# A change to a kernel

A Trainium2 kernel in raw Bass. Each change is traced through the code before it is run; then its result is given, and at the end why.

## The inputs

From the reference program:

~~~python
kernel_name = 'mk_adj_ffn_d2_adj_r2_f5fae4'
~~~

The reference program's inputs, by name, type and shape:

~~~text
x: float32 [1354, 256]
adj: float32 [1354, 1354]
L0_gnn_W: float32 [256]
L0_ffn_ln1_g: float32 [256]
L0_ffn_ln1_b: float32 [256]
L0_ffn_ln2_g: float32 [256]
L0_ffn_ln2_b: float32 [256]
L0_ffn_wq: float32 [256, 256]
L0_ffn_bq: float32 [256]
L0_ffn_wk: float32 [256, 256]
L0_ffn_bk: float32 [256]
L0_ffn_wv: float32 [256, 256]
L0_ffn_bv: float32 [256]
L0_ffn_wo: float32 [256, 256]
L0_ffn_bo: float32 [256]
L0_ffn_router_w: float32 [256, 8]
L0_ffn_router_b: float32 [8]
L0_ffn_w1: float32 [8, 256, 1024]
L0_ffn_b1: float32 [8, 1024]
L0_ffn_w2: float32 [8, 1024, 256]
L0_ffn_b2: float32 [8, 256]
L1_gnn_W: float32 [256, 256]
L1_gnn_attn_l: float32 [256, 1]
L1_gnn_attn_r: float32 [256, 1]
L1_ffn_Wg: float32 [256, 8]
L1_ffn_bg: float32 [8]
L1_ffn_W1: float32 [8, 256, 1024]
L1_ffn_b1: float32 [8, 1024]
L1_ffn_W2: float32 [8, 1024, 256]
L1_ffn_b2: float32 [8, 256]
~~~

## The kernel

This version passes the check below. Parts that the changes do not touch are left out, as marked.

~~~python
from contextlib import ExitStack
import numpy as np
import concourse.bass as bass
from concourse import mybir
F32 = mybir.dt.float32
F32R = mybir.dt.float32r
BF16 = mybir.dt.bfloat16
I32 = mybir.dt.int32
ALU = mybir.AluOpType
ACT = mybir.ActivationFunctionType
AX_X = mybir.AxisListType.X
P = 128
N = 1354
D = 256
DT = D // P
T = -(-N // P)
NP = T * P
LAST = N - (T - 1) * P
H = 8
DK = D // H
QC = 452
QB = 4
# ... lines 23 to 25 left out
NC4 = NP // QB
# ... lines 27 to 56 left out
SCALE = float(1.0 / np.sqrt(np.float32(DK)))
# ... lines 58 to 68 left out
X_PARTS = ((0, 4), (4, 8), (8, T))
C_ID = 0
# ... lines 71 to 103 left out
def build_program(nc, a, out):
    with ExitStack() as ctx:
# ... lines 106 to 116 left out
        x_res = place("x_res", [T, D])
# ... lines 118 to 136 left out
        stats = place("stats", [T, 6])
# ... lines 138 to 185 left out
        v_st = [place(f"v_st{i}", [T, 2 * DK]) for i in range(2)]
# ... lines 187 to 191 left out
        hid_hi = place("hid_hi", [T, D], F32R)
# ... lines 193 to 249 left out
        ident = const[:, C_ID:C_ID + P]
# ... lines 251 to 303 left out
        ps = ctx.enter_context(nc.psum_tensor("ps", [P, 8, 512], F32))
# ... lines 305 to 326 left out
        s_x = [sem(f"x_loaded{n}") for n in range(len(X_PARTS))]
        s_const = sem("const_loaded")
# ... lines 329 to 342 left out
        s_g0_row = sem("graph0_row_done")
        s_x1 = sem("x1_ready")
        s_stat = sem("x1_moments_ready")
# ... lines 346 to 352 left out
        s_qk_out = [sem(f"qk_written{i}") for i in range(3)]
# ... lines 354 to 454 left out
        qk_chunks = [(hi_d, lo_d, mt, c) for mt in range(DT) for hi_d, lo_d in ((q_hi_d, q_lo_d), (k_hi_d, k_lo_d))
                     for c in range(QB)]
        HALF = len(qk_chunks) // 2
        def qk_bank(n):
            return n if n < HALF else 3 + (n - HALF) % 5
        def qk_pieces(n):
            hi_d, lo_d, mt, c = qk_chunks[n]
            if hi_d is q_hi_d or c < QB - 1:
# ... lines 463 to 469 left out
        W1 = slice(0, DT * F)
        W2 = slice(DT * F, B1AT)
# ... lines 472 to 479 left out
        block = ctx.enter_context(nc.Block())
        GROUPS = [range(third * T + sum(PARTS[:n]), third * T + sum(PARTS[:n + 1]))
                  for third in range(H * THIRDS) for n in range(len(PARTS))]
        TURN = [(h + 1) * CHUNKS + h + min(4 if h else 2, (H - 1 - h) * CHUNKS) for h in range(H)]
        SLOTS = H * CHUNKS + H
        def chunk_of(slot):
            return divmod(slot - sum(at < slot for at in TURN), CHUNKS)
        FILL = TURN[0] + 7
        BESIDE = 4
        AHEAD = 14
        def slots_by(phase):
            return min(SLOTS, FILL + -(-SLOTS * (phase + 1) // len(GROUPS)) + min(phase + 1, AHEAD))
        YT_AT = 3
        @block.sync
        def _(sp):
            for n, (lo, hi) in enumerate(X_PARTS):
                sp.dma_start(x_res[:, lo:hi, :], a["x"][lo * P:hi * P, :].rearrange("(t p) d -> p t d", p=P)).then_inc(s_x[n], 16)
            sp.dma_start(const[:, :], a["const"]).then_inc(s_const, 16)
            sp.dma_start(rows[:, :, :].rearrange("p a d -> p (a d)"),
                         a["rows"].partition_broadcast(P)).then_inc(s_const, 16)
            adj = a["adj_t"].rearrange("(t p) n -> t p n", p=P)
            for j in range(3):
                sp.dma_start(adj0[j][:, :], adj[j]).then_inc(s_adj0[j], 16)
            for name, dst in (("vecs", vecs[:, :]), ("w_attn", w_attn[:, :, :, :]), ("w_graph", w_graph[:, :, 0:D]),
                              ("w_graph_t", w_graph_t[:, :, :]), ("attn_lr", attn_lr[:, :, :]),
                              ("w_router", w_router[:, :, :, :]), ("b2_l1", b2_l1[:, :])):
                sp.dma_start(dst, a[name]).then_inc(s_wts, 16)
            sp.dma_start(b1_l1[:, :, :], a["w_l1"][:, :, B1AT:W1COLS]).then_inc(s_wts, 16)
            def load_row(slots, loaded, readers, j, k):
                sp.wait_ge(readers, j - 2)
                sp.dma_start(slots[k][:, :], adj[j]).then_inc(loaded[k], 16)
            for j in range(3, T):
                load_row(adj0, s_adj0, s_alo, j, j % 3)
            sp.wait_ge(s_zero, 1)
            sp.dma_start(x0_d[0:P, :], zeros[:, 0:D]).then_inc(s_zfill, 16)
            sp.dma_start(x1_d[0:P, :], zeros[:, :]).then_inc(s_zfill, 16)
            sp.wait_ge(s_g0_row, ROWS0_DONE)
            for e in range(2):
                sp.dma_start(w_l0[e][:, :], a["w_l0"][e]).then_inc(s_w0[e], 16)
            def store_qk(n):
                hi_d, lo_d, mt, c = qk_chunks[n]
                there = (slice(mt * P, mt * P + P), slice(c * NC4, c * NC4 + NC4))
                sp.wait_ge(s_qk_hi, n + 1)
                sp.dma_start(hi_d[there], proj_hi[n % 3].bitcast(F32)[:, :]).then_inc(s_qk_out[n % 3], 16)
                sp.wait_ge(s_qk_lo, n + 1)
                sp.dma_start(lo_d[there], proj_lo[n % 3].bitcast(F32)[:, :]).then_inc(s_qk_out[n % 3], 16)
# ... lines 526 to 538 stand in the diff
                sp.dma_start(v_st[k][:, :, 0:DK], v_all[:, :, h * DK:(h + 1) * DK]).then_inc(s_v_st[k], 16)
            def load_max(h):
# ... lines 541 to 547 stand in the diff
            load_values(1, 1)
            for n in range(HALF, 2 * HALF):
                store_qk(n)
            load_max(0)
            load_stack(2)
            def store_third(h, third):
                rows_at = slice((h % 4) * DK, (h % 4 + 1) * DK)
                cols = slice(third * QC, (third + 1) * QC)
                n = h * THIRDS + third
                if n == 0:
                    sp.wait_ge(s_pad, 1)
                sp.wait_ge(s_cr, PRIMED + n + 1)
                for b, dst in enumerate((ctx_even, den_even, ctx_odd, den_odd)):
                    sp.dma_start(dst[rows_at, h // 4, cols],
                                 ctx_raw[n % 2][b * DK:(b + 1) * DK, :]).then_inc(s_cout[n % 2], 16)
            for h in range(H):
                if h >= 1:
                    if h + 2 < H:
                        if h + 2 == H // 2:
                            stored(2 * HALF)
                        sp.wait_ge(s_s2, h * UNITS)
                        load_stack(h + 2)
                    store_third(h - 1, 2)
                    if h + 1 < H:
                        load_values((h + 1) % 2, h + 1)
                store_third(h, 0)
                if h + 1 < H:
                    load_max(h + 1)
                if h + 1 < H:
                    store_third(h, 1)
            sp.wait_ge(s_norm_act, normed_act(3))
            sp.dma_start(x0_d[P:P + NP, :].rearrange("(t p) d -> p t d", p=P), nat[:, :, :]).then_inc(s_rows0, 16)
            def experts(i, last):
                for k in range(2):
                    e = i * 2 + k
                    if not last:
                        sp.wait_ge(s_w1lo, e + 1)
                        sp.wait_ge(s_w2lo, e + 1)
                        sp.dma_start(w_l0[k][:, :], a["w_l0"][bass.ds(e + 2, 1), :, :]
                                     .rearrange("a p n -> p (a n)")).then_inc(s_w0[k], 16)
                    sp.wait_ge(s_yo, PRIMED + e + 1)
                    sp.dma_start(ys0_d[bass.ds(e * CAPP, (CT - 1) * P), :].rearrange("(c p) d -> p c d", p=P),
                                 y0[k][:, 0:CT - 1, :]).then_inc(s_ys[k], 16)
                    sp.dma_start(ys0_d[bass.ds(e * CAPP + (CT - 1) * P, CREM), :],
                                 y0[k][0:CREM, CT - 1, :]).then_inc(s_ys[k], 16)
            with sp.Fori(0, E // 2 - 1) as i:
# ... lines 594 to 616 left out
            sp.dma_start(out[0:whole, :].rearrange("(t p) d -> p t d", p=P), x_res[:, 0:T - 1, :]).then_inc(s_sum0, 16)
            sp.dma_start(out[whole:N, :], x_res[0:LAST, T - 1, :]).then_inc(s_sum0, 16)
            sp.wait_ge(s_te, 1)
            sp.wait_ge(s_w1, 32)
            for e in range(RING, E):
                due = sp.value_load(ends_due[0:1, e - RING:e - RING + 1], min_val=PRIMED + 1, max_val=PRIMED + TILES1)
                sp.wait_ge(s_y1_ps, due)
                for c in range(PIECES):
                    cols = slice(c * SLOTCOLS // PIECES, (c + 1) * SLOTCOLS // PIECES)
# ... lines 626 to 629 left out
        def _(pool):
# ... lines 631 to 635 left out
            for k in range(2):
                pool.memset(v_st[k][:, 0:T - 1, DK:2 * DK], 1.0).then_inc(s_vz, 1)
                pool.memset(v_st[k][:, T - 1, DK:2 * DK], 0.0).then_inc(s_vz, 1)
            pool.wait_ge(s_vz, 5)
            for k in range(2):
                pool.memset(v_st[k][0:LAST, T - 1, DK:2 * DK], 1.0).then_inc(s_vz, 1)
            for k in range(3):
                pool.memset(k_st[k].bitcast(F32)[3 * DK:3 * DK + 2, :], 1.0).then_inc(s_kone, 1)
            pool.wait_ge(s_vz, 7)
            pool.wait_ge(s_kone, 3)
            pool.wait_ge(s_const, 32)
            pool.wait_ge(s_wts, WTS)
            pool.tensor_scalar(center[:, 0, :], ident, -1.0 / D, None, ALU.add)
            pool.memset(center[:, 1, :], -1.0 / D)
            pool.memset(head_sums[:, :, 0:P - DK], 0.0)
            for k in range(2):
                pool.tensor_tensor(head_sums[:, k, P - DK:P], ident[:, (1 - k) * DK:(2 - k) * DK],
                                   ident[:, (3 - k) * DK:(4 - k) * DK], ALU.add)
# ... lines 654 to 660 left out
            for n in range(HALF, 2 * HALF):
# ... lines 662 to 680 left out
            for n in range(PARTS1):
# ... lines 682 to 690 left out
                for half in (slice(0, SPLIT // 2), slice(SPLIT // 2, SPLIT)):
# ... lines 692 to 726 left out
                if t >= 3:
                    pool.wait_ge(s_x1_ps, t - 2)
                    pool.wait_ge(s_goal, t - 2)
                pool.indirect_dma_start(
                    out=x1t[t % 3][:, :], out_offset=None, in_=x1_d[:, :],
                    in_offset=bass.IndirectOffsetOnAxis(ap=goal[:, t:t + 1], axis=0),
                    bounds_check=P + NP - 1, oob_is_err=False).then_inc(s_x1l[t % 3], 16)
            pool.wait_ge(s_rows1, 16)
            pool.wait_ge(s_idx, GOALS_READY)
            for t in range(5):
                load_rows1(t)
            pool.wait_ge(s_sum0, 32)
            pool.wait_ge(s_te, 1)
            for t in range(TILES1):
                if t + 5 < TILES1:
                    load_rows1(t + 5)
                pool.wait_ge(s_y1, PRIMED + t + 1)
                if t:
                    pool.wait_ge(s_sum, t * 16)
                pool.indirect_dma_start(
                    out=out[:, :], out_offset=bass.IndirectOffsetOnAxis(ap=out_row[:, t:t + 1], axis=0),
                    in_=y1t[t % 2][:, :], in_offset=None, bounds_check=N - 1, oob_is_err=False,
                    compute_op=ALU.add).then_inc(s_sum, 16)
        @block.scalar
        def _(act):
            def root(k):
                act.wait_ge(s_var, k)
                act.activation(std[:, :], var[:, :], ACT.Sqrt).then_inc(s_std, 1)
            def turned(r, g, b):
                for n in range(3):
                    lo, hi = 4 * n * P, min(4 * n + 4, T) * P
                    act.wait_ge(s_tr, tr_before(r) + 2 * n + 1)
                    if g is None:
                        act.activation(nt[:, 0, lo:hi], ps[:, 2 * n, 0:hi - lo], ACT.Identity).then_inc(s_tr_act, 1)
                    else:
                        act.activation(nt[:, 0, lo:hi], ps[:, 2 * n, 0:hi - lo], ACT.Identity,
                                       bias=vecs[:, b:b + 1], scale=vecs[:, g:g + 1]).then_inc(s_tr_act, 1)
            def normed(k, src, dst):
                act.wait_ge(s_rstd, k)
                for t in range(1, T, 2):
                    act.activation(dst[:, t, :], src[:, t, :], ACT.Identity, bias=shift[:, t:t + 1],
                                   scale=rstd[:, t:t + 1]).then_inc(s_norm_act, 1)
            root(1)
            normed(1, x_res, nat)
            for j in range(T):
                act.wait_ge(s_adj0[j % 3], 16 * (j // 3 + 1))
# ... lines 773 to 778 stand in the diff
            root(3)
            normed(2, x_res, nat)
            act.wait_ge(s_wts, WTS)
            turned(0, V_G1, V_B1)
            def qk_high(n):
                act.wait_ge(s_qk_ps, n + 1)
                if n >= 3:
                    act.wait_ge(s_qk_out[n % 3], 32 * (n // 3))
                for lo, hi, bank in qk_pieces(n):
                    if n >= HALF:
                        act.activation(proj[n % 3][:, lo:hi], ps[:, bank, 0:hi - lo], ACT.Identity, bias=qk_bias(n))
                    last = act.activation(proj_hi[n % 3][:, lo:hi], ps[:, bank, 0:hi - lo], ACT.Identity, bias=qk_bias(n))
                last.then_inc(s_qk_hi, 1)
            for n in range(HALF):
                qk_high(n)
            def exps(g):
                act.wait_ge(s_s2, g + 1)
                if g >= 8:
                    act.wait_ge(s_av, PRIMED + g - 7)
                act.activation(expo[g % 8][:, :], ps[:, 3 + g % 3, 0:QC], ACT.Exp, scale=SCALE).then_inc(s_exp, 1)
            def copy_third(n):
                act.wait_ge(s_av, PRIMED + (n + 1) * T)
                act.wait_ge(s_cout[n % 2], PRIMED + n // 2 * 64)
                act.activation(ctx_raw[n % 2][:, :], ps[:, 6 + n % 2, 0:QC], ACT.Identity).then_inc(s_cr, 1)
            for t in range(T):
                act.activation(u[:, t, :], x_res[:, t, :], ACT.Identity, bias=shift_u[:, t:t + 1],
                               scale=rstd_u[:, t:t + 1]).then_inc(s_u1, 1)
            act.wait_ge(s_ones, 1)
            act.activation(psum_e[:, 0:1], ones[:, 0:1], ACT.Exp).then_inc(s_table, 1)
            for n in range(HALF, 2 * HALF):
                qk_high(n)
            act.wait_ge(s_table, 2)
            for k in range(3):
                act.wait_ge(s_qk_out[k], 32 * len(range(k, 2 * HALF, 3)))
            for j, group in enumerate(GROUPS):
                for g in group:
                    exps(g)
                if j and j % len(PARTS) == 0:
                    copy_third(j // len(PARTS) - 1)
            copy_third(H * THIRDS - 1)
            def weights_high(k, loaded):
                act.wait_ge(s_w0[k], loaded)
                for w in (W1, W2):
                    act.activation(w_hi[k][:, w], w_l0[k][:, w], ACT.Identity).then_inc(s_whi, 1)
            def root_table():
                act.activation(std[:, 0:1], ones[:, 0:1], ACT.Sqrt).then_inc(s_table, 1)
            def raw_copies(r, lo, hi):
                for t in range(lo, hi):
                    act.wait_ge(s_tr, tr_before(r) + t + 1)
                    act.activation(nt[:, :, t * P:(t + 1) * P], ps[:, 4 + t % 2, 0:DT * P].rearrange("p (c n) -> p c n", n=P),
                                   ACT.Identity).then_inc(s_tr_act, 1)
            def normed_all(k, src, dst):
                for t in range(T):
                    act.activation(dst[:, t, :], src[:, t, :], ACT.Identity, bias=shift[:, t:t + 1],
# ... lines 833 to 841 left out
            def rows_out(e, k, written):
                act.wait_ge(s_yo_ps, PRIMED + e + 1)
                act.wait_ge(s_ys[k], PRIMED + written)
                act.activation(y0[k][:, 0:2, :], ps[:, 6, :].rearrange("p (s d) -> p s d", d=D), ACT.Identity)
                act.activation(y0[k][0:CREM, 2, :], ps[0:CREM, 7, 0:D], ACT.Identity).then_inc(s_yo, 1)
            def expert0(i, k, first=False, more=True):
# ... lines 848 to 861 left out
                for c in range(DT):
                    last = act.activation(y0_t[:, c, :], ps[:, 4 + c, 0:CAPP], ACT.Identity, bias=w_l0_b2[k][:, c:c + 1])
# ... lines 864 to 872 left out
            def normed_group(n):
# ... lines 874 to 877 left out
                for t in range(lo + 1, hi, 2):
                    act.activation(nat[:, t, :], x_res[:, t, :], ACT.Identity, bias=shift[:, t:t + 1],
                                   scale=rstd[:, t:t + 1]).then_inc(s_norm_act, 1)
            def turned_group(n):
                lo, hi = ROW_GROUPS[n]
                for c in range(DT):
                    act.wait_ge(s_tr, tr_before(2) + 2 * n + c + 1)
                    act.activation(nt[:, c, lo * P:hi * P], ps[:, TURN_BANKS[n] + c, 0:(hi - lo) * P],
                                   ACT.Identity).then_inc(s_tr_act, 1)
# ... lines 887 to 909 left out
            def positive(j, k):
                act.activation(wgt[k][:, :], pq_rows[:, 0, :], ACT.Identity,
# ... lines 912 to 933 left out
            raw_copies(3, 3, T)
            act.wait_ge(s_table, 4)
            root(8)
            act.wait_ge(s_lg, 2)
            act.activation(probs[:, :, :], lg[:, :, :], ACT.Exp).then_inc(s_pexp, 1)
            normed_all(5, x_res, sent[:, :, 0:D])
            act.wait_ge(s_small, COMB_TURNED)
            for n in range(3):
                lo, hi = 4 * n * P, min(4 * n + 4, T) * P
                last = act.copy(comb_t[:, lo:hi], ps[0:E, n, 0:hi - lo])
            last.then_inc(s_combt, 1)
            act.activation(std[:, 0:1], ones[:, 0:1], ACT.Gelu_apprx_tanh)
            act.wait_ge(s_te, 1)
            def gelu1(t, k, first=False):
                e = act.value_load(tile_expert[0:1, bass.ds(t, 1)], min_val=0, max_val=E - 1)
                act.wait_ge(s_h1t_ps, t + 1)
                if not first:
                    act.wait_ge(s_h1lo, t)
                for f in range(FT):
                    last = act.activation(h1[:, f, :], ps[:, 4 + f // 4, (f % 4) * P:(f % 4 + 1) * P],
                                          ACT.Gelu_apprx_tanh, bias=b1_l1[:, bass.ds(e, 1), f])
                last.then_inc(s_h1f, 1)
                act.wait_ge(s_h1f, t + 1)
                if not first:
                    act.wait_ge(s_y1_ps, PRIMED + t - 1)
                act.activation(h1_hi[k][:, :, :], h1[:, :, :], ACT.Identity).then_inc(s_h1, 1)
            gelu1(0, 0, first=True)
            gelu1(1, 1)
            with act.Fori(1, TILES1 // 2) as i:
                for k in range(2):
                    gelu1(i * 2 + k, k)
            gelu1(TILES1 - 1, 0)
        @block.tensor
        def _(pe):
            def turn(r, k, src=nat):
                for n in range(3):
                    pe.wait_ge(s_norm_dve, normed_dve(k, min(4 * n + 3, T - 1)))
                    pe.wait_ge(s_norm_act, normed_act(k, min(4 * n + 3, T - 1)))
                    for c in range(DT):
                        for t in range(4 * n, min(4 * n + 4, T)):
                            last = pe.transpose(ps[:, 2 * n + c, (t - 4 * n) * P:(t - 4 * n + 1) * P],
                                                src[:, t, c * P:(c + 1) * P], ident)
                        last.then_inc(s_tr, 1)
            def turned(r):
                pe.wait_ge(s_tr_act, tr_act_before(r) + 3)
# ... lines 979 to 990 stand in the diff
                    return pe.matmul(sums0(t), adj_lo[j % 2][:, t * P:(t + 1) * P], hid_hi[:, j, :], start=False,
                                     stop=j == T - 1, skip_group_check=True)
                if j < T - 1:
                    for t in range(T):
                        high(t)
                    pe.wait_ge(s_alo, j + 1)
                    for t in range(T):
                        mm = low(t)
                    mm.then_inc(s_g0_row, 1)
                else:
                    pe.wait_ge(s_alo, j + 1)
                    for t in range(T):
                        high(t)
                        mm = low(t)
                        if t % 2 or t == T - 1:
                            mm.then_inc(s_g0_row, 1)
            pe.wait_ge(s_rparts, 1)
            pe.wait_ge(s_ones, 1)
            for layer, w in enumerate((w_gained[:, :, :], w_router[:, 1, :, :])):
                for c in range(DT):
                    at = (layer * DT + c) * E
                    for kt in range(DT):
                        pe.matmul(ps[:, 7, at:at + E], center[:, 0 if kt == c else 1, :], w[:, kt, :],
                                  start=kt == 0, stop=kt == DT - 1)
            for layer in range(2):
                at = 2 * DT * E + layer * E
                if layer == 0:
                    for kt in range(DT):
                        pe.matmul(ps[:, 7, at:at + E], b2_wide[:, kt, :], w_router[:, 0, kt, :], start=kt == 0, stop=False)
                mm = pe.matmul(ps[:, 7, at:at + E], ones[0:E, :], bias_diag[:, layer, :], start=layer == 1, stop=True)
            mm.then_inc(s_small, 1)
            pe.wait_ge(s_const, 32)
            turn(0, 2)
            turned(0)
            pe.wait_ge(s_wts, WTS)
            pe.wait_ge(s_table, 1)
            def qk_product(n):
                hi_d, lo_d, mt, c = qk_chunks[n]
                w = w_attn[:, 0 if hi_d is q_hi_d else 1, :, :]
                if n >= HALF + 5:
                    pe.wait_ge(s_qk_hi, n - 4)
                for kt in range(DT):
                    mm = pe.matmul(ps[:, qk_bank(n), 0:NC4], w[:, kt, mt * P:(mt + 1) * P],
                                   nt[:, kt, c * NC4:(c + 1) * NC4], start=kt == 0, stop=kt == DT - 1)
                mm.then_inc(s_qk_ps, 1)
            for n in range(HALF):
                qk_product(n)
# ... lines 1038 to 1046 left out
            def fill_slot(i):
                if i >= 3:
                    pe.wait_ge(s_mx, i - 2)
                if i in TURN:
                    pe.wait_ge(s_hl, TURN.index(i) + 1)
                    pe.transpose(ps[0:2 * T, i % 3, 0:P], m_hl.bitcast(F32)[:, :], ident).then_inc(s_s1, 1)
                else:
                    h, n = chunk_of(i)
                    if n == 0:
                        pe.wait_ge(s_stack[h % 3], h // 3 * 96 + 96)
                    pe.matmul(ps[:, i % 3, 0:KC], q_st[h % 3][0:3 * DK, (n // KB) * P:(n // KB + 1) * P],
                              k_st[h % 3][0:3 * DK, (n % KB) * KC:(n % KB + 1) * KC],
                              start=True, stop=True).then_inc(s_s1, 1)
            def scores(g):
                h, m = divmod(g, UNITS)
                third, kt = divmod(m, T)
                if m == 0:
                    pe.wait_ge(s_mload[h % 3], h // 3 * 16 + 16)
                if g >= 3:
                    pe.wait_ge(s_exp, PRIMED + g - 2)
                pe.matmul(ps[:, 3 + g % 3, 0:QC], k_st[h % 3][0:3 * DK + 2, kt * P:(kt + 1) * P],
                          q_st[h % 3][0:3 * DK + 2, third * QC:(third + 1) * QC],
                          start=True, stop=True).then_inc(s_s2, 1)
            def values(g, side, lo, hi):
                h, kt = g // UNITS, g % T
                at = 2 * DK * side
                return pe.matmul(ps[at:at + 2 * DK, 6 + g // T % 2, lo:hi], v_st[h % 2][:, kt, :], expo[g % 8][:, lo:hi],
                                 start=kt < 2, stop=kt == T - 1, skip_group_check=True)
            def group_values(group):
                first = group[0]
                if first % UNITS == 0:
                    pe.wait_ge(s_v_st[first // UNITS % 2], first // UNITS // 2 * 16 + 16)
                if first % T == 0 and first >= 2 * T:
                    pe.wait_ge(s_cr, PRIMED + first // T - 1)
                pe.wait_ge(s_exp, PRIMED + group[-1] + 1)
                for g in group:
                    if g % T == T - 1:
                        values(g, 0, 0, QC // 2)
                        values(g, 1, QC // 2, QC).then_inc(s_av, 1)
                    else:
                        values(g, g % T % 2, 0, QC).then_inc(s_av, 1)
            def last_sums(n):
                pe.wait_ge(s_cr, PRIMED + H * THIRDS - 1 + n)
                if n:
                    pe.wait_ge(s_ctx, 3)
                else:
                    pe.wait_ge(s_mx, SLOTS)
                for k in range(2):
                    mm = pe.matmul(ps[:, LAST_BANKS[n][k], 0:QC], head_sums[:, k, :],
                                   ctx_raw[(H * THIRDS - 2 + n) % 2][:, :], start=True, stop=True)
                mm.then_inc(s_wo, 1)
            pe.wait_ge(s_v, T)
# ... lines 1099 to 1107 stand in the diff
            for g in GROUPS[0]:
                scores(g)
            for j, group in enumerate(GROUPS):
                slots = list(range(slots_by(j - 1) if j else FILL, slots_by(j)))
                for g in GROUPS[j + 1] if j + 1 < len(GROUPS) else ():
                    if slots:
                        fill_slot(slots.pop(0))
                    scores(g)
                for i in slots:
                    fill_slot(i)
                group_values(group)
                if j == len(GROUPS) - len(PARTS):
                    last_sums(0)
            def turn_raw(t, r, src, ready, needed):
                pe.wait_ge(ready, needed)
                if t >= 2:
                    pe.wait_ge(s_tr_act, tr_act_before(r) + t - 1)
                for c in range(DT):
                    mm = pe.transpose(ps[:, 4 + t % 2, c * P:(c + 1) * P], src[:, t, c * P:(c + 1) * P], ident)
                mm.then_inc(s_tr, 1)
            def logits(t, layer, r):
                pe.wait_ge(s_tr_act, tr_act_before(r) + t + 1)
                for kt in range(DT):
                    mm = pe.matmul(ps[:, 6, t * E:(t + 1) * E], nt[:, kt, t * P:(t + 1) * P], router_c[:, layer, kt, :],
                                   start=kt == 0, stop=kt == DT - 1)
                if t == T - 1:
                    mm.then_inc(s_lgt_ps, 1)
            def positions(layer):
                pe.wait_ge(s_mask, 2 * layer + 1)
                pe.matmul(ps[:, 7, 0:T * E], tri_b[:, :], mask_b[:, :, :].rearrange("p t e -> p (t e)"),
                          start=True, stop=False, skip_group_check=True)
                for t in range(T - 1):
                    mm = pe.matmul(ps[:, 7, (t + 1) * E:T * E].rearrange("p (t e) -> p t e", e=E), ones_b[:, :],
                                   mask_b[:, t:t + 1, :].to_broadcast([P, T - 1 - t, E]),
                                   start=False, stop=t == T - 2, skip_group_check=True)
                if layer:
                    for t in range(T):
                        mm = pe.matmul(ps[:, 7, 256:256 + E], ones_b[:, :], mask_b[:, t, :], start=t == 0, stop=t == T - 1,
                                       skip_group_check=True)
                mm.then_inc(s_pos, 1)
            def out_product(t):
                pe.wait_ge(s_ctx, 3 if t == 2 else 2 + min((t * P + P - 1) // QC, THIRDS - 1))
                if t >= 3:
                    pe.wait_ge(s_u2, t - 2)
                for kt in range(DT):
                    mm = pe.matmul(ps[:, OUT_BANKS[t % 3], 0:D], nt[:, kt, t * P:(t + 1) * P], w_attn[:, 3, kt, :],
# ... lines 1154 to 1181 left out
            def exact(out, k, at, hi, lo, first, last):
                w_cols = slice(at, at + P)
# ... lines 1184 to 1186 left out
            def rows_out(e):
                pe.wait_ge(s_yt, PRIMED + e + 1)
                pe.wait_ge(s_yo, PRIMED + e)
                for s in range(CT):
                    w = P if s < CT - 1 else CREM
                    for c in range(DT):
                        mm = pe.transpose(ps[0:w, 6 + s // 2, (s % 2) * D + c * P:(s % 2) * D + (c + 1) * P],
                                          y0_t[:, c, s * P:s * P + w], ident)
# ... lines 1195 to 1231 left out
            def turn_group(n):
# ... lines 1233 to 1237 left out
                for c in range(DT):
                    for t in range(lo, hi):
                        last = pe.transpose(ps[:, TURN_BANKS[n] + c, (t - lo) * P:(t - lo + 1) * P],
                                            nat[:, t, c * P:(c + 1) * P], ident)
# ... lines 1242 to 1280 left out
            def graph1(j, k, first):
                for t in range(GA):
                    mm = pe.matmul(ps[:, t, 0:D + 2], wgt[k][:, t * P:(t + 1) * P],
                                   hg[:, j, :] if first else hg[:, bass.ds(j, 1), :].rearrange("p a d -> p (a d)"),
                                   start=first, stop=False, skip_group_check=True)
# ... lines 1286 to 1303 left out
            for t in range(GA):
                turn_raw(t, 3, x_res, s_xelu, 1)
# ... lines 1306 to 1310 left out
            for t in range(GA, T):
                turn_raw(t, 3, x_res, s_xelu, 2)
# ... lines 1313 to 1317 left out
            for t in range(T):
                mm = pe.transpose(ps[0:E, t // 4, (t % 4) * P:(t % 4 + 1) * P], comb[:, t, :], ident)
# ... lines 1320 to 1328 left out
            for t in range(T):
                if t == PLACES_AT:
                    places()
                pe.matmul(ps[:, B2_BANKS[t], t % 2 * D:(t % 2 + 1) * D], comb_t[:, t * P:(t + 1) * P], b2_l1[:, :],
                          start=t % 2 == 0, stop=t % 2 == 1 or t == T - 1, skip_group_check=True).then_inc(s_b2, 1)
            pe.wait_ge(s_w1, 32)
            pe.wait_ge(s_te, 1)
            def xs1_in(t, k, loaded):
                pe.wait_ge(s_x1l[k], loaded)
                pe.wait_ge(s_x1t, t)
                for c in range(DT):
                    mm = pe.transpose(ps[:, 0, c * P:(c + 1) * P], x1t[k][:, c * P:(c + 1) * P], ident)
# ... lines 1341 to 1356 left out
            def h1_turn(t):
                pe.wait_ge(s_h1pre, t + 1)
                pe.wait_ge(s_h1f, t)
                for f in range(FT):
                    mm = pe.transpose(ps[:, 4 + f // 4, (f % 4) * P:(f % 4 + 1) * P], h1pre[:, f * P:(f + 1) * P], ident)
                mm.then_inc(s_h1t_ps, 1)
            def down1(t, k):
# ... lines 1364 to 1368 left out
                for f in range(FT):
                    at = AT2 + f * 2 * D
                    pe.matmul(ps[:, 6, :], h1_hi[k][:, f, :], part_of(at, 2 * D), start=f == 0, stop=False,
                              skip_group_check=True)
                    mm = pe.matmul(ps[:, 6, 0:D], h1_lo[k][:, f, :], part_of(at, D), start=False, stop=f == FT - 1,
                                   skip_group_check=True)
# ... lines 1375 to 1399 left out
        def _(dve):
# ... lines 1401 to 1412 left out
                return dve.scalar_tensor_tensor(out=out[:, :], in0=mv[:, :, 0], scalar=-1.0, in1=factor[:, :],
                                                op0=ALU.mult, op1=ALU.mult)
            def moments():
                for t in range(T):
                    last = dve.bn_aggr(mv[:, t, :], stats[:, t, :])
                step(last)
            def apply(t, src, dst):
                return dve.tensor_scalar(dst[:, t, :], src[:, t, :], mv[:, t, 0:1], rstd[:, t:t + 1],
                                         ALU.subtract, ALU.mult)
            def normed(src, dst, masked=False):
                moments()
                inverse_root(mv[:, :, 1], rstd)
                minus_mean(rstd, shift).then_inc(s_rstd, 1)
                for t in range(0, T, 2):
                    last = apply(t, src, dst)
                    if masked and t == T - 1:
                        step(last)
                        last = dve.tensor_scalar(dst[:, t, :], dst[:, t, :], valid[:, t:t + 1], None, ALU.mult)
                    last.then_inc(s_norm_dve, 1)
            def turned(r, g, b):
                for n in range(3):
                    lo, hi = 4 * n * P, min(4 * n + 4, T) * P
                    dve.wait_ge(s_tr, tr_before(r) + 2 * n + 2)
                    src = ps[:, 2 * n + 1, 0:hi - lo]
                    if g is None:
                        dve.tensor_copy(nt[:, 1, lo:hi], src).then_inc(s_tr_dve, 1)
                    else:
                        dve.tensor_scalar(nt[:, 1, lo:hi], src, vecs[:, g + 1:g + 2], vecs[:, b + 1:b + 2],
                                          ALU.mult, ALU.add).then_inc(s_tr_dve, 1)
            for n, (lo, hi) in enumerate(X_PARTS):
                dve.wait_ge(s_x[n], 16)
                for t in range(lo, hi):
                    last = dve.bn_stats(stats[:, t, :], x_res[:, t, :])
            step(last)
            normed(x_res, nat)
            dve.wait_ge(s_const, 32)
            for t in range(T):
                dve.wait_ge(s_norm_dve, normed_dve(1, t))
                dve.wait_ge(s_norm_act, normed_act(1, t))
                step(dve.tensor_tensor(nat[:, t, :], nat[:, t, :], rows[:, 2, :], ALU.mult))
                step(dve.tensor_copy(hid_hi[:, t, :], nat[:, t, :]))
                dve.tensor_tensor(hid_lo[:, t, :], nat[:, t, :], hid_hi.bitcast(F32)[:, t, :], ALU.subtract).then_inc(s_hid, 1)
                dve.wait_ge(s_ahi, t + 1)
                dve.tensor_tensor(adj_lo[t % 2][:, :], adj0[t % 3][:, :], adj_hi[t % 2].bitcast(F32)[:, :],
                                  ALU.subtract).then_inc(s_alo, 1)
            dve.tensor_copy(tri_b[:, :], const[:, C_TRI:C_TRI + P])
# ... lines 1459 to 1467 stand in the diff
                        dve.wait_ge(s_stat, b)
                        dve.bn_aggr(mv[:, t, :], stats[:, t, :])
# ... lines 1470 to 1482 stand in the diff
            step(dve.tensor_tensor(rstd[:, :], rstd[:, :], mv[:, :, 1], ALU.mult))
# ... lines 1484 to 1489 stand in the diff
            dve.wait_ge(s_wts, WTS)
            turned(0, V_G1, V_B1)
            def qk_low(n):
                dve.wait_ge(s_qk_hi, n + 1)
                for lo, hi, bank in qk_pieces(n):
                    last = dve.scalar_tensor_tensor(out=proj_lo[n % 3][:, lo:hi], in0=ps[:, bank, 0:hi - lo], scalar=qk_bias(n),
                                                    in1=proj_hi[n % 3].bitcast(F32)[:, lo:hi], op0=ALU.add, op1=ALU.subtract)
                last.then_inc(s_qk_lo, 1)
            for n in range(HALF):
                qk_low(n)
            dve.wait_ge(s_vz, 1)
            for t in range(T):
                w = P if t < T - 1 else LAST
                dve.wait_ge(s_v_ps, t + 1)
                dve.tensor_tensor(v_all[0:w, t, :], ps[0:w, t % 8, 0:D], rows[0:w, 0, :], ALU.add).then_inc(s_v, 1)
            def empty_slot(i):
                dve.wait_ge(s_s1, i + 1)
                if i in TURN:
                    h = TURN.index(i)
                    if h >= 1:
                        dve.wait_ge(s_mload[(h - 1) % 3], (h - 1) // 3 * 16 + 16)
                    dve.tensor_copy(m_rows[:, :], ps[0:2 * T, i % 3, 0:P]).then_inc(s_mx, 1)
                else:
                    h, n = chunk_of(i)
                    dve.tensor_reduce(mx4[:, n // KB, n % KB:n % KB + 1], ps[:, i % 3, 0:KC], AX_X, ALU.max).then_inc(s_mx, 1)
                    if n == CHUNKS - 1:
                        neg_max(h, i)
            def neg_max(h, i):
                dve.wait_ge(s_mx, i + 1)
                dve.tensor_reduce(negm[:, :], mx4[:, :, :], AX_X, ALU.max).then_inc(s_mq, 1)
                dve.wait_ge(s_mq, h * 2 + 1)
                dve.tensor_scalar(m_hl[:, 0:T], negm[:, :], -1.0, None, ALU.mult).then_inc(s_mq, 1)
                dve.wait_ge(s_mq, h * 2 + 2)
                dve.scalar_tensor_tensor(out=m_hl[:, T:2 * T], in0=negm[:, :], scalar=-1.0, in1=m_hl.bitcast(F32)[:, 0:T],
                                         op0=ALU.mult, op1=ALU.subtract).then_inc(s_hl, 1)
            def normalize(c, cols, placed, rows_at=slice(0, P)):
                for n in placed:
                    dve.wait_ge(s_cout[n % 2], PRIMED + 64 * (n // 2 + 1))
                den_at, ctx_at = den_even[rows_at, c, cols], ctx_even[rows_at, c, cols]
                step(dve.tensor_tensor(den_at, den_at, den_odd[rows_at, c, cols], ALU.add))
                dve.tensor_tensor(ctx_at, ctx_at, ctx_odd[rows_at, c, cols], ALU.add)
                step(dve.reciprocal(den_at, den_at))
                return dve.tensor_tensor(ctx_at, ctx_at, den_at, ALU.mult)
            def normalize_last(n):
                den_bank, ctx_bank = LAST_BANKS[n]
                dve.wait_ge(s_wo, LAST_DONE[n])
                rows_at = slice(P - DK, P)
                cols = third[1 + n]
                step(dve.reciprocal(den_even[rows_at, 1, cols], ps[rows_at, den_bank, 0:QC]))
                dve.tensor_tensor(ctx_even[rows_at, 1, cols], ps[rows_at, ctx_bank, 0:QC], den_even[rows_at, 1, cols],
# ... lines 1540 to 1544 left out
            third = [slice(n * QC, (n + 1) * QC) for n in range(THIRDS)]
            final = [(H - 1) * THIRDS + n for n in range(THIRDS)]
            normalize(0, slice(0, COVER), (H // 2 * THIRDS - 2, H // 2 * THIRDS - 1)).then_inc(s_ctx, 1)
            for n in (1, 2):
                step(normalize(1, third[n], (final[n] - THIRDS,), slice(0, P - DK)))
            normalize(1, third[0], (final[0],)).then_inc(s_ctx, 1)
            normalize_last(0)
            def add_out(t):
                dve.wait_ge(s_wo, t + 3 if t else 2)
                dve.tensor_tensor(u[:, t, :], u[:, t, :], ps[:, OUT_BANKS[t % 3], 0:D], ALU.add).then_inc(s_u2, 1)
                if t >= 1:
                    dve.wait_ge(s_u2, t)
                    dve.bn_stats(stats[:, t - 1, :], u[:, t - 1, :])
                if t >= 3:
                    dve.bn_aggr(mv[:, t - 3, :], stats[:, t - 3, :])
# ... lines 1560 to 1564 left out
            step(dve.bn_stats(stats[:, T - 1, :], u[:, T - 1, :]))
            for t in range(T - 3, T - 1):
                dve.bn_aggr(mv[:, t, :], stats[:, t, :])
            step(dve.bn_aggr(mv[:, T - 1, :], stats[:, T - 1, :]))
# ... lines 1569 to 1675 left out
            dve.tensor_tensor(x_res[:, :, :], x_res[:, :, :], u[:, :, :], ALU.add).then_inc(s_x1u, 1)
# ... lines 1677 to 1683 left out
            def normed_group(n):
                lo, hi = ROW_GROUPS[n]
                for t in range(lo, hi):
                    dve.wait_ge(s_gath[t], 16)
                    dve.tensor_tensor(x_res[:, t, :], x_res[:, t, :], nat[:, t, :], ALU.add).then_inc(s_x2, 1)
                    if t > lo:
                        dve.wait_ge(s_x2, t)
                        dve.bn_stats(stats[:, t - 1, :], x_res[:, t - 1, :])
                dve.wait_ge(s_x2, hi)
                step(dve.bn_stats(stats[:, hi - 1, :], x_res[:, hi - 1, :]))
                for t in range(lo, hi):
                    last = dve.bn_aggr(mv[:, t, :], stats[:, t, :])
# ... lines 1696 to 1702 left out
                for t in range(lo, hi, 2):
                    last = apply(t, x_res, nat)
# ... lines 1705 to 1762 left out
            def elu(n, lo, hi):
# ... lines 1764 to 1766 left out
                xf = x_res[:, lo:hi, :].rearrange("p t d -> p (t d)")
# ... lines 1768 to 1772 left out
                for t in range(lo, hi):
                    last = dve.bn_stats(stats[:, t, :], x_res[:, t, :])
                step(last)
                for t in range(lo, hi):
                    last = dve.bn_aggr(mv[:, t, :], stats[:, t, :])
# ... lines 1778 to 1825 left out
            for half in range(2):
                n = slice(half * T, half * T + T)
# ... lines 1828 to 1853 left out
            for t in range(0, T, 2):
                w = min(2, T - t)
                dve.wait_ge(s_b2, t + w)
                dve.tensor_tensor(x_res[:, t:t + w, :], x_res[:, t:t + w, :],
# ... lines 1858 to 1960 left out
~~~

## The check

Each version is built for the chip and then run in the instruction-level simulator with its race detector on. The run must end, and the outputs must be finite and agree with the reference within bounds. A version can fail by a data race, a semaphore race, a deadlock, NaN or inf, wrong values, a read of memory that it has not written, or a refusal by the build. The simulator fills memory that was never written with NaN and refuses most reads of bytes that still belong to an earlier tile.

## Change 1, to the kernel above

~~~diff
--- before.py
+++ after.py
@@ -526,13 +526,12 @@
             def stored(count):
                 for k in range(3):
                     sp.wait_ge(s_qk_out[k], 32 * len(range(k, count, 3)))
-            for n in range(HALF):
-                store_qk(n)
-            stored(HALF)
-            def load_stack(h):
+            def load_queries(h):
                 k, rows_at = h % 3, slice(h * DK, (h + 1) * DK)
                 for b, src in enumerate((q_hi_d, q_hi_d, q_lo_d)):
                     sp.dma_start(q_st[k].bitcast(F32)[b * DK:(b + 1) * DK, :], src[rows_at, :]).then_inc(s_stack[k], 16)
+            def load_keys(h):
+                k, rows_at = h % 3, slice(h * DK, (h + 1) * DK)
                 for b, src in enumerate((k_hi_d, k_lo_d, k_hi_d)):
                     sp.dma_start(k_st[k].bitcast(F32)[b * DK:(b + 1) * DK, :], src[rows_at, :]).then_inc(s_stack[k], 16)
             def load_values(k, h):
@@ -541,7 +540,17 @@
                 sp.wait_ge(s_mx, TURN[h] + 1)
                 sp.dma_start(q_st[h % 3].bitcast(F32)[3 * DK:3 * DK + 2, :].rearrange("c (t p) -> c t p", p=P),
                              m_rows.bitcast(F32)[:, :]).then_inc(s_mload[h % 3], 16)
-            load_stack(0)
+            def load_stack(h):
+                load_queries(h)
+                load_keys(h)
+            for n in range(QB + 2):
+                store_qk(n)
+            sp.wait_ge(s_qk_out[0], 64)
+            load_queries(0)
+            for n in range(QB + 2, HALF):
+                store_qk(n)
+            stored(HALF)
+            load_keys(0)
             load_stack(1)
             sp.wait_ge(s_v, T)
             load_values(0, 0)
@@ -773,6 +782,11 @@
                 if j >= 2:
                     act.wait_ge(s_g0_row, j - 1)
                 act.activation(adj_hi[j % 2][:, :], adj0[j % 3][:, :], ACT.Identity).then_inc(s_ahi, 1)
+            for b in range(6):
+                w = min(2, T - 2 * b)
+                act.wait_ge(s_stat, b + 1)
+                act.activation(x_res[:, 2 * b:2 * b + w, :], ps[:, b, 0:w * D].rearrange("p (t d) -> p t d", d=D),
+                               ACT.Identity).then_inc(s_x1, 1)
             act.wait_ge(s_small, ROUTER_DONE)
             act.copy(router_all[:, :], ps[:, 7, 0:2 * DT * E + 2 * E]).then_inc(s_table, 1)
             root(2)
@@ -979,12 +993,17 @@
                 pe.wait_ge(s_tr_dve, tr_dve_before(r) + 3)
             def sums0(t):
                 return ps[:, t // 2, (t % 2) * D:(t % 2 + 1) * D]
+            pe.wait_ge(s_const, 32)
+            for n, (lo, hi) in enumerate(X_PARTS):
+                pe.wait_ge(s_x[n], 16)
+                for t in range(lo, hi):
+                    pe.matmul(sums0(t), ident, x_res[:, t, :], start=t % 2 == 0, stop=False, skip_group_check=True)
             for j in range(T):
                 pe.wait_ge(s_hid, j + 1)
                 pe.wait_ge(s_ahi, j + 1)
                 def high(t):
                     rows_at = adj_hi[j % 2][:, t * P:(t + 1) * P]
-                    pe.matmul(sums0(t), rows_at, hid_hi[:, j, :], start=j == 0 and t % 2 == 0, stop=False,
+                    pe.matmul(sums0(t), rows_at, hid_hi[:, j, :], start=False, stop=False,
                               skip_group_check=True)
                     pe.matmul(sums0(t), rows_at, hid_lo[:, j, :], start=False, stop=False, skip_group_check=True)
                 def low(t):
@@ -1099,9 +1118,9 @@
             pe.wait_ge(s_kone, 3)
             pe.wait_ge(s_vz, 7)
             for n in range(HALF, 2 * HALF):
-                qk_product(n)
                 for i in range((n - HALF) * BESIDE, (n - HALF + 1) * BESIDE):
                     fill_slot(i)
+                qk_product(n)
             for i in range(HALF * BESIDE, FILL):
                 fill_slot(i)
             pe.wait_ge(s_qk_hi, 2 * HALF)
@@ -1459,9 +1478,9 @@
             dve.wait_ge(s_ones, 1)
             dve.tensor_copy(ones_b[:, :], ones[:, :])
             def stats_of(b):
-                dve.wait_ge(s_x1, b + 1)
+                dve.wait_ge(s_g0_row, T + b)
                 for t in range(2 * b, min(2 * b + 2, T)):
-                    last = dve.bn_stats(stats[:, t, :], x_res[:, t, :])
+                    last = dve.bn_stats(stats[:, t, :], ps[:, b, t % 2 * D:(t % 2 + 1) * D])
                 last.then_inc(s_stat, 1)
                 for t in range(2 * b - 2, 2 * b):
                     if t >= 0:
@@ -1470,13 +1489,7 @@
                 if b == 5:
                     dve.wait_ge(s_stat, 6)
             for b in range(6):
-                w = min(2, T - 2 * b)
-                dve.wait_ge(s_g0_row, T + b)
-                dve.tensor_tensor(x_res[:, 2 * b:2 * b + w, :], x_res[:, 2 * b:2 * b + w, :],
-                                  ps[:, b, 0:w * D].rearrange("p (t d) -> p t d", d=D), ALU.add).then_inc(s_x1, 1)
-                if b:
-                    stats_of(b - 1)
-            stats_of(5)
+                stats_of(b)
             step(dve.bn_aggr(mv[:, T - 1, :], stats[:, T - 1, :]))
             inverse_root(mv[:, :, 1], rstd_u)
             step(dve.tensor_tensor(rstd[:, :], rstd_u[:, :], rstd_u[:, :], ALU.mult))
@@ -1484,6 +1497,7 @@
             inverse_root(rstd[:, :], shift)
             step(dve.tensor_tensor(rstd[:, :], shift[:, :], rstd_u[:, :], ALU.mult))
             minus_mean(rstd_u, shift_u)
+            dve.wait_ge(s_x1, 6)
             minus_mean(rstd, shift).then_inc(s_rstd, 1)
             for t in range(0, T, 2):
                 apply(t, x_res, nat).then_inc(s_norm_dve, 1)
~~~

### Trace

1. The hunks, in order.
- H1, sync: the first `store_qk` loop and `stored(HALF)` leave this place; `load_stack` splits into `load_queries` and `load_keys` (`q_st`, `k_st`, `s_stack`).
- H2, sync: stores 0..5, then `sp.wait_ge(s_qk_out[0], 64)`, `load_queries(0)`, stores 6..7, `stored(HALF)`, `load_keys(0)`. Touches `q_hi_d`, `q_lo_d`, `s_qk_out[0..2]`, `s_stack[0]`.
- H3, scalar: six copies from PSUM banks 0..5 into `x_res`, waiting on `s_stat`, incrementing `s_x1`.
- H4, tensor: identity matmuls seed `sums0(t)` with `x_res`; `high` loses its `start`. Waits on `s_const` and `s_x`.
- H5, tensor: `qk_product(n)` moves behind its four `fill_slot` calls (banks 0..2 and 3..7).
- H6, vector: `stats_of` waits on `s_g0_row` and reads PSUM.
- H7, vector: the residual add and its `s_x1` increments go; `stats_of(b)` runs for b = 0..5.
- H8, vector: `dve.wait_ge(s_x1, 6)` before the `s_rstd` increment.

2. Numbers. T = ceil(1354/128) = 11, DT = 2, QB = 4, NC4 = 1408/4 = 352. `qk_chunks` has 2·2·4 = 16 entries, so HALF = 8. Chunks 0..3 are q with mt = 0 and c = 0..3. Chunks 4..7 are k with mt = 0. Chunk n stores two DMAs, each adding 16 to `s_qk_out[n % 3]`.

3. H2: what does `load_queries(0)` read? It reads `src[rows_at, :]` with rows 0:32 and all columns of `q_hi_d` and `q_lo_d`. Those bytes are written by chunks 0, 1, 2 and 3, at columns 0:352, 352:704, 704:1056 and 1056:1408. Their semaphores are slot 0, slot 1, slot 2 and slot 0.

4. H2: what does the new wait cover? Stores 0..5 map to slots 0, 1, 2, 0, 1, 2. Slot 0 holds only chunks 0 and 3 at that point, since chunk 6 is issued later. The value 64 is therefore the full count and means that both chunks have landed. Chunks 1 and 2 sit on other semaphores, and the sync engine has no direct wait on them.

5. Does anything else order chunks 1 and 2 before the load? `store_qk(4)` holds `sp.wait_ge(s_qk_hi, n + 1)`, a wait for 5. That increment comes from `qk_high(4)`, which first runs `act.wait_ge(s_qk_out[n % 3], 32 * (n // 3))`, that is slot 1 ≥ 32.
- Only chunk 1's two DMAs can supply that 32, because chunk 4's store is issued after this activation.
- `store_qk(5)` waits for `s_qk_hi` ≥ 6, and `qk_high(5)` waits for slot 2 ≥ 32, which is chunk 2.
- The chain is DMA completion, ScalarE wait, activation completion, `s_qk_hi`, sync wait, issue of the load.
This explains the bound `QB + 2`, and the suspicion closes on those two waits.

6. H2: is 64 an unambiguous value? Slot 0 passes 32 when chunk 0 lands, and `qk_high(3)` waits on that before chunk 3 can be stored. Chunk 6 follows the sync wait for 64 and `qk_high(6)`'s wait for 64. `stored(8)` asks for 96, 96 and 64, as in the original, and precedes `load_keys(0)` and `load_stack(1)`. `s_stack[0]` still totals six DMAs, 96, which matches `h // 3 * 96 + 96` at h = 0.

7. H2: the destination `q_st[0]` is now written earlier, while stores 6 and 7 are pending. Does it share bytes with `proj_hi`, `proj_lo` or another buffer that is still live? The `place` lines for these are left out. The load comes after `s_qk_hi` ≥ 6 and `s_qk_lo` ≥ 6, so all graph-0 work is behind it. Formerly the stack loads were followed by `qk_high(8..15)`, `store_qk(8..15)` and `qk_product` still using `proj_hi`, `proj_lo` and `nt`, so those cannot overlap `q_st[0]`.

8. H4: flags. For t = 0, `start=True` clears the written-bits of bank 0 and writes columns 0:256. For t = 1, `start=False` finds clear bits in 256:512 and overwrites. For t = 10, `start=True` covers bank 5. The Trainium skill, "PSUM — Partial Sum Buffer", gives this idiom: the first flag on the first matmul in the bank only, with disjoint columns. All later `high` and `low` matmuls add onto set bits, so bank b ends as x plus the graph sums.
- Operands: `ident` and `x_res` are of the same kind as in `pe.transpose(..., src[:, t, ...], ident)` with `src = x_res`, and plain fp32 matmuls use `center`. Shapes are K = 128, M = 128, N = 256 ≤ 512.
- Writers: `s_const` ≥ 32 is the full count of two DMAs, and `s_x[n]` ≥ 16 covers each part.

9. H6 and H3: bank sharing. `s_g0_row` reaches 10 after j = 9. The last row adds one at t = 1, 3, 5, 7, 9 and 10, giving 11..16. `T + b` is thus bank b complete, and TensorE continues only in higher banks. VectorE reads bank b, then increments `s_stat` on the last `bn_stats`. ScalarE reads bank b only after `s_stat` ≥ b + 1, while VectorE is on bank b + 1. The router matmuls write bank 7, which neither engine reads here. For b = 5, w = 1 and only columns 0:256 are read, all written by t = 10.

10. H3: overwrite of `x_res`. Its earlier readers are:
- the seed matmuls, done before `s_g0_row` ≥ 11, since the Trainium skill, "TensorE: Matmul & The Clock Gate", states that matmuls complete in program order;
- VectorE's first `apply` and ScalarE's first `normed`, both waited on through `s_norm_dve` and `s_norm_act` in the `hid` loop, ahead of `s_stat`.
All of them precede the copy through the `s_stat` chain.

11. H8: later readers of `x_res`. `apply` follows `dve.wait_ge(s_x1, 6)`. `normed(2, x_res, nat)` waits for `s_rstd` ≥ 2, incremented after that wait, and the `u` activations come later still. `turn(0, 2)` rewrites banks 0..5 after `s_norm_dve` and `s_norm_act`, so after all six copies. `s_x1` again totals 6.

12. Deadlock? The ScalarE copies need `s_stat`, which needs only `s_g0_row`. `root(2)` and `root(3)` come after the copies, so VectorE's `inverse_root` calls and the H8 wait can be met. `bn_aggr` for t = 2b−2 and 2b−1 keeps `wait_ge(s_stat, b)`, and t = 10 follows the wait for 6. The removed block's `s_g0_row` wait has moved into `stats_of`.

13. H5. Slot 0 waits for `s_stack[0]` ≥ 96, which needs chunks 0..7 only; the first fills now come before product 8.
- `s_mx` waits depend on VectorE's `empty_slot`. The loop that calls it is in lines left out.
- The engine order per n becomes fills 4(n−8)..4(n−8)+3, then product n. If VectorE placed `qk_low(n)` before those slots, fill 3 would wait for `s_mx` ≥ 1 behind a product not yet issued.
- The printed lines point away from that: `qk_high` writes a full `proj[n % 3]` for n ≥ HALF, and `qk_product` frees banks on `s_qk_hi` alone. VectorE therefore does not read those banks in the second half, and a pool loop over `range(HALF, 2 * HALF)` exists.
- FILL ≥ 32 slots stay within heads 0 and 1, both loaded before stores 8..15.
- Banks 0..2 and 3..7 are disjoint, and both follow `pe.wait_ge(s_v, T)`.

14. Weighing. No printed line yields a fault. The riskiest new access is `load_queries(0)` reading chunks 1 and 2. It is closed by `act.wait_ge(s_qk_out[n % 3], 32 * (n // 3))` for n = 4 and 5, reached through `sp.wait_ge(s_qk_hi, n + 1)`. Remaining risks are the unseen layout of `q_st[0]`, the unseen second-half waits and the rounding of the seed matmul. The version is expected to pass.

Verdict before the run: it passes the check (chance of passing: 77 in 100).

### Result

The version passed the check. It also gave the right result on a Trainium2 chip.

## Why change 1 passed

A near version failed with a data race:

~~~text
PsumBankConflict: PSUM bank conflict (core 0): Activation READ(ps) and the earlier DVE READ(ps) both use PSUM bank 0, partitions 0-31, and nothing orders them: the earlier instruction is DVE instruction #79 and engine Activation is only synchronized with DVE instructions through #75.
Prior Instruction I-8855 : DVE BNStats out=[dt.float32@stats_65_set+6:[[66, 128], [1, 6]]] in=[dt.float32@ps_set+256:[[4096, 128], [1, 256]]]  update:S[x1_moments_ready]++1
Current Instruction I-1582 : ACT Activation wait:S[graph0_row_done]>=11 out=[dt.float32@x_res_49_set:[[2816, 128], [1, 512]]] in=[dt.float32@ps_set:[[4096, 128], [1, 512]], 0, 1, 0] func=ActivationFunctionType.Identity  update:S[x1_ready]++1
~~~

From that version to this one:

~~~diff
--- before.py
+++ after.py
@@ -785,5 +785,5 @@
             for b in range(6):
                 w = min(2, T - 2 * b)
-                act.wait_ge(s_g0_row, T + b)
+                act.wait_ge(s_stat, b + 1)
                 act.activation(x_res[:, 2 * b:2 * b + w, :], ps[:, b, 0:w * D].rearrange("p (t d) -> p t d", d=D),
                                ACT.Identity).then_inc(s_x1, 1)
~~~

The change could most easily have broken at PSUM banks 0..5. After it, two engines read each bank of graph sums: VectorE with `bn_stats` and ScalarE with the copy into `x_res`. In the kernel before the change, VectorE's add was the only printed reader of these sums, so no such pair existed.

The deciding rule is in the Trainium skill, "PSUM — Partial Sum Buffer": two engines on one bank and quadrant at once collide, reads against reads included, and colliding readers mostly get wrong data. The message applies the same rule.

The line that keeps it right is `act.wait_ge(s_stat, b + 1)`. `last.then_inc(s_stat, 1)` sits on the last `bn_stats` of bank b, so the copy of bank b starts after VectorE has left it, and the `bn_stats` that follow read higher banks only.

The near version had `act.wait_ge(s_g0_row, T + b)`, the same wait as VectorE's. Both engines are released by one TensorE increment, 11 for b = 0, and nothing orders them. The message shows this pair: I-1582 waits on `graph0_row_done` ≥ 11 and reads 512 columns of bank 0. I-8855 is the `bn_stats` for t = 1, reading `ps_set+256` and writing `stats_65_set+6`, and it carries the `x1_moments_ready` increment that I-1582 does not wait for. No chip run of the near version is shown.

The trace in hindsight. Step 9 decided it: ScalarE reads bank b only after `s_stat` ≥ b + 1, with `s_g0_row` at 11..16. No step's conclusion is found false, but step 10's list of earlier readers of `x_res` is incomplete: it leaves out VectorE's first `dve.bn_stats(stats[:, t, :], x_res[:, t, :])`. The omission is harmless, since that read stands ahead of the `s_stat` increments in VectorE's own program. Step 14 ranked `load_queries(0)` as the riskiest access; the near version shows that the `s_stat` wait also carries the result, and no run tests the step 5 chain by removal (not run). Step 7 rested on left-out `place` lines, step 12 on the left-out bodies of `inverse_root` and `step`, and step 13 inferred the second-half waits, which are in left-out lines, from printed ones. The simulator pass settles these doubts for the check: no race on `q_st[0]`, no deadlock from the moved `qk_product(n)`. The seed matmul's rounding stayed within bounds, and the chip run also gave the right result.

To carry over. When a change gives a PSUM bank a second reading engine, check that one reader waits, directly or through another engine, for the other's last read of that bank, as on a semaphore incremented by that read. Both waiting on the matmul's semaphore orders each after the writer but not against each other.
